# Spectral mixing and normalization, then modulated deformable convolution with residual

A Trainium2 kernel in raw Bass, and a series of changes to it. Each change is traced through the code, then its result is given.

The kernel adds a spectral mixing result to the input images, normalizes it, and passes it through a modulated deformable 3 by 3 convolution with a residual, four images of 32 channels per group. The convolution works on pairs of rows in a software pipeline: in step N, VectorE, ScalarE and GpSimd build hat weights in `HT` from offsets in `U`. GpSimd multiplies them into `prod`, VectorE transposes each of six rounds into `PT`, and TensorE expands them into `pE`, which ScalarE and VectorE copy into `A`. TensorE then multiplies `A` with the transposed image strips `XT` into `pV`, and the samples go through `VS` and `v2` to the convolution in `pM`. Double buffers selected by `q` and counting semaphores such as `prod_done`, `pt_done`, `e_done` and `v_done` order the engines, and a gather path is used only when the size of an offset exceeds `REACH`.

## The inputs

The reference program's inputs, by name, type and shape:

~~~text
x: float32 [8, 32, 128, 128]
L0_conv_w_x_r: float32 [32, 32, 16]
L0_conv_w_x_i: float32 [32, 32, 16]
L0_conv_w_y_r: float32 [32, 32, 16]
L0_conv_w_y_i: float32 [32, 32, 16]
L0_conv_mix_w: float32 [32, 32]
L0_conv_mix_b: float32 [32]
L1_conv_w_om: float32 [27, 32, 3, 3]
L1_conv_b_om: float32 [27]
L1_conv_weight: float32 [32, 32, 3, 3]
L1_conv_bias: float32 [32]
~~~

## The kernel

This version passes the check below. Parts that the changes do not touch are left out, as marked.

~~~python
import concourse.bass as bass
from concourse import mybir
from contextlib import ExitStack
fp32 = mybir.dt.float32
fp16 = mybir.dt.float16
i32 = mybir.dt.int32
u32 = mybir.dt.uint32
ALU = mybir.AluOpType
ACT = mybir.ActivationFunctionType
AX = mybir.AxisListType
C = 32
H = W = 128
IPG = 4
P = IPG * C
HW = H * W
MODES = 16
KS = 3
TAPS = KS * KS
REACH = 2
NSH = 2 * REACH + 1
REG_R, REG_C = 8, 16
TILE_R, TILE_C = 2, 8
TOP, LEFT = 3, 4
PADR = TOP + H + TOP
PADC = LEFT + W + LEFT
NT = W // TILE_C
NPAIR = H // TILE_R
PX = TILE_R * W
OMC = 3 * TAPS
OMG = IPG * C
SQ = NSH * NSH
BLK = 32
QUADS = P // BLK
ROUNDS = KS * TILE_R
RB = IPG * KS
RPX = RB * BLK
RW = QUADS * RPX
SLOT = IPG * NT
YXM = 3 * ROUNDS // TILE_R * RB
VGROUPS = [(0, 1, 2), (3, 4, 5), (6, 7, 8), (9, 10, 11), (12, 13), (14, 15)]
TAPC = TAPS * TILE_R * TILE_C
OM_AT, OMT_AT, CONV_AT = 0, 1, 4
T_AT = (1, 2, 3, 5)
HATS_AT = 2
V_ACT = (1, 1, 1, 0, 1, 1)
UNROLL = 2
NV2 = IPG * KS
BN_EPS = 1e-5
XCH = 512
NXC = HW // XCH
RPC = XCH // W
LOADS = 8
XHR = 8
def v_count(act, gi):
    return sum(1 for a in V_ACT[:gi] if a == act)
VN = [v_count(0, len(VGROUPS)), v_count(1, len(VGROUPS))]
def build(nc, g_count, x, wxr, wxi, wyr, wyi, mixt, mixb, womt, bom, wct, biasc,
          dft, inv, ident_d, perm, sel, cols, gtab, out):
    ctx = ExitStack()
    with ctx:
        def sb(name, shape, dt=fp32):
            return ctx.enter_context(nc.sbuf_tensor(name, shape, dt))
        def pb(name, shape, dt=fp32):
            return ctx.enter_context(nc.psum_tensor(name, shape, dt))
        def sem(name):
            return ctx.enter_context(nc.semaphore(name))
        x1_d = nc.dram_tensor("x1_scratch", (g_count * P, HW), fp32, kind="Internal").ap()
        xh_d = nc.dram_tensor("xh_scratch", (g_count * P, PADR * PADC), fp32, kind="Internal").ap()
        xt_d = nc.dram_tensor("xt_scratch", (g_count * IPG * HW, C), fp32, kind="Internal").ap()
        AW = ROUNDS * RW
        VW = NT * TAPC
        UW = TILE_R * 2 * TAPS * IPG * NSH
        OMW = IPG * TILE_R * PADC
# ... lines 74 to 76 left out
        X = [big[:, g * HW:(g + 1) * HW] for g in range(g_count)]
        A, VS, XT = areas[0:2], areas[2:4], areas[4:6]
        PT = areas[6].rearrange("p (s n) -> p s n", s=2)
        U = areas[7].rearrange("p (i m k) -> p i m k", i=TILE_R, k=NSH)
        HT = areas[8].rearrange("p (s i m k) -> p s i m k", s=2, i=TILE_R, k=NSH)
# ... lines 82 to 121 left out
        def take(rows, n, dt=fp32):
            t = big[0:rows, at[0]:at[0] + n]
            at[0] += n
            return t if dt == fp32 else t.bitcast(dt)
# ... lines 126 to 226 left out
        OWN = 31
        NCONST = 9
        NBLOCK = 4 * IPG + 2 * KS
        N_XH = H // XHR
        PAIRS = g_count * NPAIR
        LOADROWS = H // LOADS
        LOADCH = NXC // LOADS
        def wait(eng, s, v):
            if not (isinstance(v, int) and v <= 0):
                eng.wait_ge(s, v)
        def steps(eng, step):
            def peeled(first, end):
                for N in range(first, end):
                    step(N, N % 2, [0 <= N - k < PAIRS for k in range(4)], lambda n: divmod(n, NPAIR))
            peeled(0, 4)
            for g in range(g_count):
                first, loops = g * NPAIR + 4, (NPAIR - 5) // UNROLL
                with eng.Fori(0, loops) as j:
                    for q in range(UNROLL):
                        step(j * UNROLL + (first + q), q % 2, [True] * 4,
                             lambda n, g=g: (g, n - g * NPAIR))
                peeled(first + loops * UNROLL, (g + 1) * NPAIR + (4 if g + 1 < g_count else 3))
        def evacuate(q, gi):
            tiles = VGROUPS[gi]
            n = len(tiles)
            dst = VS[q].rearrange("p (k t n) -> p t k n", k=KS, t=NT)[:, tiles[0]:tiles[0] + n]
            return dst, pV[gi % 2][:, 0:n * TAPC].rearrange("p (t k n) -> p t k n", t=n, k=KS)
        def expanded(q, r, h):
            src = pE[:, h * 1024:(h + 1) * 1024].rearrange("p (a n) -> p n a", a=2)[:, 0:RPX, :]
            src = src.rearrange("p (j n) a -> p n a j", j=2)
            return A[q][:, r * RW + h * (RW // 2):r * RW + (h + 1) * (RW // 2)] \
                .rearrange("p (n a j) -> p n a j", a=2, j=2), src
        def rounds(on, N, q, r, ahead):
            if r + ahead < ROUNDS:
                return (N - 1, 1 - q, r + ahead) if on[1] else None
            return (N, q, r + ahead - ROUNDS) if on[0] else None
        block = ctx.enter_context(nc.Block())
        @block.sync
        def _(sp):
            def load_images(g):
                xg = x[g * IPG:(g + 1) * IPG].rearrange("b c h w -> (b c) (h w)")
                for i in range(LOADS):
                    lo, hi = i * LOADROWS * W, (i + 1) * LOADROWS * W
                    sp.dma_start(X[g][:, lo:hi], xg[:, lo:hi]).then_inc(x_ld[g][i], 16)
            sp.dma_start(ident[:, :], ident_d).then_inc(ident_ld, 16)
            load_images(0)
            for dst, src in ((dft_s[:, :], dft), (inv_s[:, :], inv),
                             (wsp[:, 0, :], wxr.rearrange("c o f -> c (o f)")),
                             (wsp[:, 1, :], wxi.rearrange("c o f -> c (o f)")),
                             (wsp[:, 2, :], wyr.rearrange("c o f -> c (o f)")),
                             (wsp[:, 3, :], wyi.rearrange("c o f -> c (o f)")),
                             (cols_s[:, :], cols),
                             (perm_s[:, :], perm), (sel_s[:, :, :], sel)):
                sp.dma_start(dst, src).then_inc(const_ld, 16)
            for g in range(1, g_count):
                load_images(g)
# ... lines 283 to 312 left out
            def load_window(n, q, place):
                g, local = place(n)
                wait(sp, strips_done, n - 1)
                src = local * (TILE_R * PADC)
                sp.dma_start(win[:, q, :, :].rearrange("p a b -> p (a b)"),
                             xh_d[g * P:(g + 1) * P, bass.ds(src, REG_R * PADC)]).then_inc(win_ld[q], 16)
                wait(sp, om_done, n - 1)
                for ky in range(KS):
                    rows = xh_d[g * P:(g + 1) * P, bass.ds(src + (TOP - 1 + ky) * PADC, TILE_R * PADC)]
                    sp.dma_start(wino[ky * C:(ky + 1) * C, q, :, :, :].rearrange("c b r x -> c b (r x)"),
                                 rows.rearrange("(b c) n -> c b n", b=IPG)).then_inc(wino_ld[q], 16)
            def step(N, q, on, place):
                if isinstance(N, int) and N == 0:
                    load_window(0, 0, place)
                if not isinstance(N, int) or N + 1 < PAIRS:
                    load_window(N + 1, 1 - q, place)
                if on[3]:
                    g, local = place(N - 3)
                    sp.wait_ge(out_ready, N - 2)
                    sp.dma_start(out[g * P:(g + 1) * P, bass.ds(local * PX, PX)], outs[:, 1 - q, :]) \
                        .then_inc(out_st[1 - q], 16)
                if on[1]:
                    g, local = place(N - 1)
                    wait(sp, out_ready, N - 2)
                    sp.dma_start(x1r[:, 1 - q, :], x1_d[g * P:(g + 1) * P, bass.ds(local * PX, PX)]) \
                        .then_inc(x1_ld[1 - q], 16)
                if on[2]:
                    sp.wait_ge(v_act, (N - 1) * VN[1])
                    sp.wait_ge(v_dve, (N - 1) * VN[0])
                    wait(sp, conv_done, N - 2)
                    for b in range(IPG):
                        for ky in range(KS):
                            sp.dma_start(v2[ky * C:(ky + 1) * C, b, :, :].rearrange("c k n -> c (k n)"),
                                         VS[q][b * C:(b + 1) * C, ky * KS * PX:(ky + 1) * KS * PX]) \
                                .then_inc(v2_ld, 16)
# ... lines 348 to 352 left out
            with sp.If(far > 0):
# ... lines 354 to 369 left out
                for i in range(images):
                    m = g_sem[i // IPG]
                    at0 = (i % IPG) * H
                    with sp.Fori(0, H) as y:
# ... lines 374 to 377 left out
                        sp.wait_ge(m["out"], y + (at0 + 1))
                        sp.nop(nofuse=True)
                        sp.dma_start(out[i * C:(i + 1) * C, bass.ds(y * W, W)], g_out).then_inc(m["store"], 16)
                        sp.wait_ge(m["store"], (y + (at0 + 1)) * 16)
                        sp.nop(nofuse=True)
        @block.gpsimd
        def _(pool):
            for t in (mwb[:, :], wom[:, :, :], bom_s[:, :], zero[:, :], stg[:, :, :, :],
                      reach[:, :, :], prod[:, :, :, :]):
                last = nc.gpsimd.memset(t, 0.0)
            last.then_inc(zeroed, 1)
            def step(N, q, on, place):
                for r in range(ROUNDS):
                    ahead = rounds(on, N, q, r, 2)
                    if ahead:
                        n, qn, rn = ahead
                        i, ky = rn % TILE_R, rn // TILE_R
                        if rn == 0:
                            pool.wait_ge(hats_done, n + 1)
                        wait(pool, pt_done, n * ROUNDS + rn - 1)
                        pool.nop(nofuse=True)
                        o = ky * RB
                        hy = HT[:, qn, i, o:o + RB, :].rearrange("p m (s o) -> p m s o", o=1)
                        hx = HT[:, qn, i, TAPS * IPG + o:TAPS * IPG + o + RB, :] \
                            .rearrange("p m (o s) -> p m o s", o=1)
                        nc.gpsimd.tensor_tensor(
                            prod[:, rn % 2, :, 0:SQ].rearrange("p m (a b) -> p m a b", a=NSH),
                            hy.to_broadcast([P, RB, NSH, NSH]), hx.to_broadcast([P, RB, NSH, NSH]),
                            ALU.mult).then_inc(prod_done, 1)
                    if on[1] and r == 0:
                        n = N - 1
                        pool.wait_ge(win_ld[1 - q], (n - (1 - q)) * 8 + 16)
                        wait(pool, t_done, n * 4)
                        pool.nop(nofuse=True)
                        nc.gpsimd.tensor_copy(strips[:, :, :, :].rearrange("p s r x -> p r s x"),
                                              win[:, 1 - q, :, :].rearrange("p r (s x) -> p r s x", x=TILE_C))                             .then_inc(strips_done, 1)
                    if on[0] and r == HATS_AT:
                        h = HT[:, q, :, :, :].rearrange("p i m k -> p (i m k)")
                        pool.wait_ge(abs_done, N + 1)
                        pool.nop(nofuse=True)
                        nc.gpsimd.tensor_scalar(h, U.rearrange("p i m k -> p (i m k)"), -1.0, 1.0,
                                                ALU.mult, ALU.add).then_inc(lin_done, 1)
                        pool.wait_ge(lin_done, 2 * N + 1)
                        pool.nop(nofuse=True)
                        nc.gpsimd.tensor_scalar(h, h, 0.0, None, ALU.max).then_inc(lin_done, 1)
                        pool.wait_ge(lin_done, 2 * N + 2)
                        pool.wait_ge(msk_done, N + 1)
                        pool.nop(nofuse=True)
                        hy = HT[:, q, :, 0:TAPS * IPG, :]
                        m = msk[:, :, :].rearrange("p i (m o) -> p i m o", o=1)
                        nc.gpsimd.tensor_tensor(hy, hy, m.to_broadcast([P, TILE_R, TAPS * IPG, NSH]),
                                                ALU.mult).then_inc(hats_done, 1)
            steps(pool, step)
            pool.wait_ge(flag_set, 1)
            far = pool.value_load(flag_i[0:1, 0:1], min_val=0, max_val=1)
            with pool.If(far > 0):
                pool.wait_ge(g_ready, 1)
                for i in range(images):
                    m = g_sem[i // IPG]
                    at0 = (i % IPG) * H
                    with pool.Fori(0, H) as y:
                        pool.wait_ge(m["idx"], y + (at0 + 1))
                        pool.nop(nofuse=True)
                        for k in range(4 * TAPS):
                            nc.gpsimd.indirect_dma_start(
                                out=g_val[:, k * C:(k + 1) * C], out_offset=None, in_=xt_d,
                                in_offset=bass.IndirectOffsetOnAxis(ap=g_idx[:, k:k + 1], axis=0)) \
                                .then_inc(g_gather[i][k // TAPS], 16)
                        pool.wait_ge(m["valT"], y + (at0 + 1))
                        pool.nop(nofuse=True)
        @block.scalar
        def _(act):
            act.wait_ge(const_ld, 16 * NCONST)
            def deviation(g, n):
                act.wait_ge(aggr, n * g_count + g + 1)
                nc.scalar.activation(col1[:, g, 5 * n:5 * n + 1], mv[:, g, 1:2], ACT.Sqrt,
                                     bias=cols_s[:, 3:4]).then_inc(sd_done, 1)
            for g in range(g_count):
                deviation(g, 0)
            act.wait_ge(zeroed, 1)
            def normalize(g, j, q):
                nc.scalar.activation(
                    stg[:, q, :, LEFT:LEFT + W],
                    X[g][:, bass.ds(j * (2 * XHR * W) + q * XHR * W, XHR * W)]
                    .rearrange("p (a b) -> p a b", b=W),
                    ACT.Identity, bias=col1[:, g, 7:8], scale=col1[:, g, 6:7]).then_inc(xh_done, 1)
            for g in range(g_count):
                deviation(g, 1)
# ... lines 466 to 477 left out
            def step(N, q, on, place):
                for r in range(ROUNDS):
                    if on[1]:
                        act.wait_ge(e_done, (N - 1) * ROUNDS + (r + 1))
                        if r == 0:
                            wait(act, v_done, (N - 2) * len(VGROUPS))
                        nc.scalar.activation(*expanded(1 - q, r, 0), ACT.Copy).then_inc(e_act, 1)
                    if on[0] and r == OM_AT:
                        act.wait_ge(om_done, N + 1)
                        wait(act, omT_done, N)
                        nc.scalar.activation(
                            om_s[:, :].rearrange("p (i j t) -> p i j t", i=TILE_R, t=NT),
                            pM[:, 0:PX].rearrange("p (i t j) -> p i j t", i=TILE_R, t=NT),
                            ACT.Identity, bias=bom_s[:, 0:1]).then_inc(om_act, 1)
                    if on[0] and r == OMT_AT + 1:
                        u = U.rearrange("p i m k -> p (i m k)")
                        act.wait_ge(sub_done, N + 1)
                        nc.scalar.activation(u, u, ACT.Abs).then_inc(abs_done, 1)
                    if on[2] and V_ACT[r]:
                        act.wait_ge(v_done, (N - 2) * len(VGROUPS) + (r + 1))
                        if v_count(1, r) == 0:
                            wait(act, v2_ld, (N - 3) * (16 * NV2))
                        nc.scalar.activation(*evacuate(q, r), ACT.Copy).then_inc(v_act, 1)
                    if on[0] and r == OMT_AT:
                        act.wait_ge(omT_done, N + 1)
                        wait(act, hats_done, N)
                        nc.scalar.activation(
                            msk[:, :, :],
                            pM[:, 0:PX].rearrange("p (i m) -> p i m", i=TILE_R)[:, :, 2 * TAPS * IPG:3 * TAPS * IPG],
                            ACT.Sigmoid).then_inc(msk_done, 1)
                    if on[1] and r in T_AT:
                        k = T_AT.index(r)
                        act.wait_ge(t_done, (N - 1) * 4 + (k + 1))
                        if k == 0:
                            wait(act, v_done, (N - 3) * len(VGROUPS) + len(VGROUPS))
                        nc.scalar.activation(XT[1 - q][:, k * 512:(k + 1) * 512], pR[:, :],
                                             ACT.Copy).then_inc(xt_done, 1)
# ... lines 515 to 525 left out
        def _(dve):
            own = [0]
            def link(ins):
                own[0] += 1
                ins.then_inc(dve_own, 1)
                dve.wait_ge(dve_own, own[0])
            for g in range(g_count):
                for i in range(LOADS):
                    dve.wait_ge(x_ld[g][i], 16)
                    with dve.Fori(i * LOADCH, (i + 1) * LOADCH) as k:
                        part = X[g][:, bass.ds(k * XCH, XCH)]
                        nc.vector.tensor_reduce(sums[:, g, 0, bass.ds(k * RPC, RPC)],
                                                part.rearrange("p (a b) -> p a b", b=W), AX.X, ALU.add)
                        nc.vector.bn_stats(stats[:, bass.ds(k, 1), :].rearrange("p a b -> p (a b)"),
                                           part).then_inc(stats_done, 1)
# ... lines 541 to 546 left out
            for g in range(g_count):
# ... lines 548 to 555 left out
                nc.vector.tensor_scalar(hats[:, g, :, :], sums[:, g, :, :], col1[:, g, 3:4],
                                        col1[:, g, 2:3], ALU.mult, ALU.add).then_inc(hat_done, 1)
                dve.wait_ge(blocks_ld, 16 * NBLOCK)
                nc.vector.scalar_tensor_tensor(out=wm[:, g, :], in0=mwb[:, :], scalar=col1[:, g, 1:2],
                                               in1=ident[:, :], op0=ALU.mult, op1=ALU.add).then_inc(hat_done, 1)
            for g in range(g_count):
                dve.wait_ge(hatT_done, g + 1)
# ... lines 563 to 586 left out
            for g in range(g_count):
                link(nc.vector.tensor_tensor(col1[:, g, 4:5], pR[:, g:g + 1], mixb_s[:, :], ALU.add))
                nc.vector.tensor_scalar(xx[:, g, 0, :], pM[:, g * 2 * H:g * 2 * H + H], col1[:, g, 4:5],
                                        None, ALU.add)
                link(nc.vector.tensor_copy(xx[:, g, 1, :], pM[:, g * 2 * H + H:g * 2 * H + 2 * H]))
            for g in range(g_count):
                with dve.Fori(0, NXC // 2) as j:
                    for q in range(2):
                        k = j * 2 + q
                        dve.wait_ge(mix_done, k + (g * NXC + 1))
                        for r in range(RPC):
                            row = j * (2 * RPC) + (q * RPC + r)
                            last = nc.vector.scalar_tensor_tensor(
                                out=X[g][:, bass.ds(j * (2 * XCH) + (q * XCH + r * W), W)],
                                in0=pD[q][:, r * W:(r + 1) * W], scalar=xx[:, g, 0, bass.ds(row, 1)],
                                in1=xx[:, g, 1, :], op0=ALU.add, op1=ALU.add)
                        last.then_inc(x1_rows, 1)
                        dve.wait_ge(x1_rows, k + (g * NXC + 1))
# ... lines 605 to 611 left out
                link(nc.vector.reciprocal(col1[:, g, 6:7], col1[:, g, 5:6]))
                nc.vector.scalar_tensor_tensor(out=col1[:, g, 7:8], in0=mv[:, g, 0:1], scalar=-1.0,
                                               in1=col1[:, g, 6:7], op0=ALU.mult, op1=ALU.mult).then_inc(norm1, 1)
            dve.wait_ge(x1_st, 16 * LOADS * g_count)
            dve.wait_ge(xh_done, N_XH * g_count)
            def turn(n, rn):
                dve.wait_ge(prod_done, n * ROUNDS + (rn + 1))
                wait(dve, e_done, n * ROUNDS + (rn - 1))
                nc.vector.transpose(PT[:, rn % 2, :], prod[:, rn % 2, :, :].rearrange("p m k -> p (m k)")) \
                    .then_inc(pt_done, 1)
            def step(N, q, on, place):
                for r in range(ROUNDS):
                    if on[1]:
                        dve.wait_ge(e_done, (N - 1) * ROUNDS + (r + 1))
                        if r == 0:
                            wait(dve, v_done, (N - 2) * len(VGROUPS))
                        nc.vector.tensor_copy(*expanded(1 - q, r, 1)).then_inc(e_dve, 1)
                    ahead = rounds(on, N, q, r, 1)
                    if ahead:
                        n, qn, rn = ahead
                        turn(n, rn)
                    if on[0] and r == OMT_AT:
                        dve.wait_ge(msk_done, N + 1)
                        wait(dve, lin_done, 2 * N)
                        wait(dve, reach_done, N)
                        off = pM[:, 0:PX].rearrange("p (i m) -> p i m", i=TILE_R)[:, :, 0:2 * TAPS * IPG]
                        shape = [P, TILE_R, 2 * TAPS * IPG, NSH]
                        grid = cols_s[:, 4:4 + NSH].rearrange("p (a b k) -> p a b k", a=1, b=1)
                        nc.vector.tensor_tensor(U,
                                                off.rearrange("p i (m o) -> p i m o", o=1).to_broadcast(shape),
                                                grid.to_broadcast(shape), ALU.subtract).then_inc(sub_done, 1)
                    if on[0] and r == HATS_AT:
                        dve.wait_ge(abs_done, N + 1)
                        nc.vector.tensor_tensor(reach[:, :, :], U[:, :, :, REACH], reach[:, :, :],
                                                ALU.max).then_inc(reach_done, 1)
                    if on[2] and not V_ACT[r]:
                        dve.wait_ge(v_done, (N - 2) * len(VGROUPS) + (r + 1))
                        if v_count(0, r) == 0:
                            wait(dve, v2_ld, (N - 3) * (16 * NV2))
                        nc.vector.tensor_copy(*evacuate(q, r)).then_inc(v_dve, 1)
                    if on[3] and r == CONV_AT:
                        n = N - 3
                        dve.wait_ge(conv_done, n + 1)
                        dve.wait_ge(x1_ld[1 - q], (n - (1 - q)) * 8 + 16)
                        m = (n - (1 - q)) * 8
                        if not (isinstance(m, int) and m == 0):
                            dve.wait_ge(out_st[1 - q], m)
                        nc.vector.scalar_tensor_tensor(out=outs[:, 1 - q, :], in0=pM[:, PX:2 * PX],
                                                       scalar=bias_s[:, 0:1], in1=x1r[:, 1 - q, :],
                                                       op0=ALU.add, op1=ALU.add).then_inc(out_ready, 1)
            steps(dve, step)
            dve.wait_ge(reach_done, NPAIR * g_count)
            link(nc.vector.tensor_reduce(rmax[:, :], reach[:, :, :].rearrange("p a b -> p (a b)"), AX.X, ALU.max))
            nc.vector.tensor_tensor(rmax[:, :], rmax[:, :], cols_s[:, 2:3], ALU.min).then_inc(reach_col, 1)
            dve.wait_ge(reach_row, 1)
            link(nc.vector.tensor_reduce(flag[:, 0:1], pM[0:1, 0:P], AX.X, ALU.max))
            link(nc.vector.tensor_scalar(flag[:, 1:2], flag[:, 0:1], float(REACH), None, ALU.is_gt))
            nc.vector.tensor_copy(flag_i[:, :], flag[:, 1:2]).then_inc(flag_set, 1)
            dve.wait_ge(flag_set, 1)
            far = dve.value_load(flag_i[0:1, 0:1], min_val=0, max_val=1)
            with dve.If(far > 0):
# ... lines 673 to 677 left out
                def v4(t):
                    return t.rearrange("p (a d k) -> p a d k", a=2, d=2)
                for i in range(images):
                    m = g_sem[i // IPG]
                    at0 = (i % IPG) * H
                    with dve.Fori(0, H) as y:
                        done = [0]
                        def chain(ins):
                            done[0] += 1
                            ins.then_inc(m["own"], 1)
                            dve.wait_ge(m["own"], y * OWN + (at0 * OWN + done[0]))
# ... lines 689 to 719 left out
                        chain(last)
                        v.tensor_scalar(g_idx, g_fidx, float(i * HW), None, ALU.add).then_inc(m["idx"], 1)
                        for n in range(4):
                            dve.wait_ge(g_gather[i][n], (y + 1) * (16 * TAPS))
# ... lines 724 to 737 left out
                        v.scalar_tensor_tensor(out=g_out, in0=pV[0][0:C, 0:W], scalar=bias_s[0:C, 0:1], in1=g_x1,
                                               op0=ALU.add, op1=ALU.add).then_inc(m["out"], 1)
        @block.tensor
        def _(pe):
            mm = nc.tensor.matmul
            pe.wait_ge(ident_ld, 16)
            for g in range(g_count):
                def add_rows(k, start, stop):
                    return mm(pD[g][:, :], ident[:, :], X[g][:, bass.ds(k * XCH, XCH)], start=start, stop=stop)
                for i in range(LOADS):
# ... lines 748 to 754 left out
                    with pe.Fori(lo, hi) as k:
                        add_rows(k, False, False)
                add_rows(NXC - 1, False, True).then_inc(colsum_done, 1)
            pe.wait_ge(const_ld, 16 * NCONST)
            for g in range(g_count):
# ... lines 760 to 797 left out
            def mix(g, j, q):
                mm(pD[q][:, :], wm[:, g, :], X[g][:, bass.ds(j * (2 * XCH) + q * XCH, XCH)],
                   start=True, stop=True).then_inc(mix_done, 1)
            for g in range(g_count):
                first = 0
# ... lines 803 to 810 left out
            pe.wait_ge(blocks_ld, 16 * NBLOCK)
            def expand(n, rn):
                pe.wait_ge(pt_done, n * ROUNDS + (rn + 1))
                wait(pe, e_act, n * ROUNDS + rn)
                wait(pe, e_dve, n * ROUNDS + rn)
                i, ky = rn % TILE_R, rn // TILE_R
                for ox in range(KS + 1):
                    slots = [(kx, ox - kx) for kx in range(KS - 1, -1, -1) if 0 <= ox - kx < 2]
                    for u in range(QUADS):
                        part = slice(u * BLK, (u + 1) * BLK)
                        src = PT[part, rn % 2, :].rearrange("p (b m) -> p b m", b=IPG)
                        dst = pE[:, u * 512:u * 512 + RPX]
                        at = [(KS - 1 - kx) * BLK + j * NT for kx, j in slots]
                        to = [j * KS * SLOT + kx * SLOT for kx, j in slots]
                        if len(slots) == 1:
                            rhs = src[:, :, at[0]:at[0] + NT]
                            o = dst[:, to[0]:to[0] + SLOT]
                        else:
                            e = to[1] - to[0]
                            rhs = PT[part, rn % 2, :].rearrange("p (b h m) -> p h b m", b=IPG, h=2)
                            rhs = rhs[:, :, :, at[0]:at[0] + NT]
                            o = dst[:, to[0]:to[0] + 2 * e].rearrange("p (h n) -> p h n", h=2)[:, :, 0:SLOT]
                        last = mm(o, sel_s[part, (i + ky) * (KS + 1) + ox, :], rhs, start=True, stop=True)
                last.then_inc(e_done, 1)
            def step(N, q, on, place):
                for r in range(ROUNDS):
                    if on[1]:
                        expand(N - 1, r)
                    if on[2]:
                        n = N - 2
                        tiles = VGROUPS[r]
                        if r == 0:
                            pe.wait_ge(e_act, n * ROUNDS + ROUNDS)
                            pe.wait_ge(e_dve, n * ROUNDS + ROUNDS)
                            pe.wait_ge(xt_done, n * 4 + 4)
                        before = r - 2 if r >= 2 else len(VGROUPS) - 2 + r
                        a = V_ACT[before]
                        wait(pe, (v_dve, v_act)[a], (n if r >= 2 else n - 1) * VN[a] + v_count(a, before) + 1)
                        av = A[q].rearrange("p (m n j) -> p n m j", n=SLOT, j=4)
                        for t in tiles:
                            o = (t - tiles[0]) * TAPC
                            for b in range(IPG):
                                last = mm(pV[r % 2][b * C:(b + 1) * C, o:o + TAPC],
                                          XT[q][:, t * P + b * C:t * P + (b + 1) * C],
                                          av[:, b * NT + t, :, :], start=True, stop=True)
                        last.then_inc(v_done, 1)
                    if on[0] and r == OM_AT:
                        wait(pe, sub_done, N)
                        wait(pe, msk_done, N)
                        wait(pe, out_ready, N - 3)
                        pe.wait_ge(wino_ld[q], (N - q) * (8 * KS) + 16 * KS)
                        for kx in range(KS):
                            x0 = LEFT - 1 + kx
                            for b in range(IPG):
                                last = mm(pM[b * C:(b + 1) * C, 0:PX], wom[:, kx, :],
                                          wino[0:KS * C, q, b, :, x0:x0 + W],
                                          start=(kx == 0), stop=(kx == KS - 1))
                        last.then_inc(om_done, 1)
                    if on[3] and r == CONV_AT:
                        n = N - 3
                        pe.wait_ge(v2_ld, (n + 1) * (16 * NV2))
                        wait(pe, out_ready, n)
                        if on[0]:
                            pe.wait_ge(sub_done, N + 1)
                            pe.wait_ge(msk_done, N + 1)
                        for kx in range(KS):
                            for b in range(IPG):
                                last = mm(pM[b * C:(b + 1) * C, PX:2 * PX]
                                          .rearrange("p (i t j) -> p t i j", i=TILE_R, t=NT), wc[:, kx, :],
                                          v2[:, b, :, :].rearrange("p k n -> p (k n)")
                                          .rearrange("p (m k j) -> p m k j", k=KS, j=4)[:, :, kx, :],
                                          start=(kx == 0), stop=(kx == KS - 1))
                        last.then_inc(conv_done, 1)
                    if on[0] and r == OMT_AT:
                        pe.wait_ge(om_act, N + 1)
                        for i in range(TILE_R):
                            last = mm(pM[:, i * P:(i + 1) * P], om_s[:, i * W:(i + 1) * W], perm_s[:, :],
                                      start=True, stop=True)
                        last.then_inc(omT_done, 1)
                    if on[1] and r in T_AT:
                        n = N - 1
                        t4 = T_AT.index(r)
                        wait(pe, xt_done, n * 4 + t4)
                        if t4 == 0:
                            pe.wait_ge(strips_done, n + 1)
# ... lines 896 to 907 left out
            with pe.If(far > 0):
# ... lines 909 to 913 left out
                for i in range(images):
                    m = g_sem[i // IPG]
                    at0 = (i % IPG) * H
                    with pe.Fori(0, H) as y:
                        pe.wait_ge(m["load"], (y + (at0 + 1)) * 32)
                        for t in range(TAPS):
                            ky, kx = divmod(t, KS)
                            x0 = LEFT - 1 + kx
                            last = mm(pR[:, 0:OMC], g_win[:, ky, x0:x0 + W], g_wom[:, t, :],
                                      start=(t == 0), stop=(t == TAPS - 1))
# ... lines 924 to 934 left out
def constants():
    import numpy as np
    a = {}
    h = np.arange(H)
    f = np.arange(MODES)
    ang = 2 * np.pi * ((h[:, None] * f[None, :]) % H) / H
    a["dft"] = np.concatenate([np.cos(ang), -np.sin(ang)], 1).astype(np.float32)
    wgt = np.where(f == 0, 1.0, 2.0)[:, None] / H
    a["inv"] = np.concatenate([wgt * np.cos(ang.T), -wgt * np.sin(ang.T)], 0).astype(np.float32)
    a["inv"][MODES] = 0.0
    a["ident"] = np.eye(P, dtype=np.float32)
    cols = np.zeros((P, 4 + NSH), np.float32)
    cols[:, 2] = 3e38
    cols[:, 3] = BN_EPS
    cols[:, 4:] = np.arange(NSH) - REACH
    a["cols"] = cols
    perm = np.zeros((P, P), np.float32)
    for f in range(3):
        for k in range(TAPS):
            ky, kx = divmod(k, KS)
            for b in range(IPG):
                perm[b * C + f * TAPS + k, f * TAPS * IPG + ky * RB + b * KS + KS - 1 - kx] = 1
    a["perm"] = perm
    sel = np.zeros((QUADS, BLK, TILE_R + KS - 1, KS + 1, REG_C // TILE_C, REG_R, TILE_C), np.float32)
    for u in range(QUADS):
# ... lines 960 to 967 left out
    a["gtab"] = np.concatenate([np.broadcast_to(k // KS - 1.0, (P, TAPS)),
                                (k % KS - 1.0)[None, :] + np.arange(W)[:, None],
                                np.broadcast_to(np.arange(H) * 1.0, (P, H))], 1).astype(np.float32)
    return a
def kernel(x, L0_conv_w_x_r, L0_conv_w_x_i, L0_conv_w_y_r, L0_conv_w_y_i, L0_conv_mix_w, L0_conv_mix_b,
# ... lines 973 to 991 left out
    args = [nc.dram_tensor("in_" + k, arrays[k].shape, mybir.dt.from_np(arrays[k].dtype),
                           kind="ExternalInput").ap() for k in names]
    out = nc.dram_tensor("out", (n * C, HW), fp32, kind="ExternalOutput").ap()
# ... lines 995 to 998 left out
~~~

## The check

Each version is built for the chip and then run in the instruction-level simulator with its race detector on. The run must end, and the outputs must be finite and agree with the reference within bounds. A version can fail by a data race (a PSUM bank conflict among them), a semaphore race, a deadlock, NaN or inf, wrong values, a read of memory that it has not written, or a refusal by the build. The simulator fills memory that was never written with NaN and refuses most reads of bytes that still belong to an earlier tile.

## Change 1, to the kernel above

~~~diff
--- before.py
+++ after.py
@@ -252,10 +252,9 @@
             dst = VS[q].rearrange("p (k t n) -> p t k n", k=KS, t=NT)[:, tiles[0]:tiles[0] + n]
             return dst, pV[gi % 2][:, 0:n * TAPC].rearrange("p (t k n) -> p t k n", t=n, k=KS)
         def expanded(q, r, h):
-            src = pE[:, h * 1024:(h + 1) * 1024].rearrange("p (a n) -> p n a", a=2)[:, 0:RPX, :]
-            src = src.rearrange("p (j n) a -> p n a j", j=2)
+            src = pE[:, h * 1024:(h + 1) * 1024].rearrange("p (a n) -> p a n", a=2)[:, :, 0:RPX]
             return A[q][:, r * RW + h * (RW // 2):r * RW + (h + 1) * (RW // 2)] \
-                .rearrange("p (n a j) -> p n a j", a=2, j=2), src
+                .rearrange("p (a n j) -> p a n j", a=2, j=2), src.rearrange("p a (j n) -> p a n j", j=2)
         def rounds(on, N, q, r, ahead):
             if r + ahead < ROUNDS:
                 return (N - 1, 1 - q, r + ahead) if on[1] else None
@@ -493,6 +492,10 @@
                         u = U.rearrange("p i m k -> p (i m k)")
                         act.wait_ge(sub_done, N + 1)
                         nc.scalar.activation(u, u, ACT.Abs).then_inc(abs_done, 1)
+                        act.wait_ge(abs_done, N + 1)
+                        wait(act, prod_done, (N - 1) * ROUNDS)
+                        nc.scalar.activation(HT[:, q, :, :, :].rearrange("p i m k -> p (i m k)"), u, ACT.Relu,
+                                             bias=cols_s[:, 1:2], scale=-1.0).then_inc(lin_done, 1)
                     if on[2] and V_ACT[r]:
                         act.wait_ge(v_done, (N - 2) * len(VGROUPS) + (r + 1))
                         if v_count(1, r) == 0:
@@ -621,18 +624,18 @@
                     .then_inc(pt_done, 1)
             def step(N, q, on, place):
                 for r in range(ROUNDS):
+                    ahead = rounds(on, N, q, r, 1)
+                    if ahead:
+                        n, qn, rn = ahead
+                        turn(n, rn)
                     if on[1]:
                         dve.wait_ge(e_done, (N - 1) * ROUNDS + (r + 1))
                         if r == 0:
                             wait(dve, v_done, (N - 2) * len(VGROUPS))
                         nc.vector.tensor_copy(*expanded(1 - q, r, 1)).then_inc(e_dve, 1)
-                    ahead = rounds(on, N, q, r, 1)
-                    if ahead:
-                        n, qn, rn = ahead
-                        turn(n, rn)
                     if on[0] and r == OMT_AT:
                         dve.wait_ge(msk_done, N + 1)
-                        wait(dve, lin_done, 2 * N)
+                        wait(dve, lin_done, N)
                         wait(dve, reach_done, N)
                         off = pM[:, 0:PX].rearrange("p (i m) -> p i m", i=TILE_R)[:, :, 0:2 * TAPS * IPG]
                         shape = [P, TILE_R, 2 * TAPS * IPG, NSH]
@@ -846,7 +849,7 @@
                         before = r - 2 if r >= 2 else len(VGROUPS) - 2 + r
                         a = V_ACT[before]
                         wait(pe, (v_dve, v_act)[a], (n if r >= 2 else n - 1) * VN[a] + v_count(a, before) + 1)
-                        av = A[q].rearrange("p (m n j) -> p n m j", n=SLOT, j=4)
+                        av = A[q].rearrange("p (m n j) -> p n m j", n=SLOT, j=2)
                         for t in tiles:
                             o = (t - tiles[0]) * TAPC
                             for b in range(IPG):
@@ -878,7 +881,7 @@
                                 last = mm(pM[b * C:(b + 1) * C, PX:2 * PX]
                                           .rearrange("p (i t j) -> p t i j", i=TILE_R, t=NT), wc[:, kx, :],
                                           v2[:, b, :, :].rearrange("p k n -> p (k n)")
-                                          .rearrange("p (m k j) -> p m k j", k=KS, j=4)[:, :, kx, :],
+                                          .rearrange("p (m k j) -> p m k j", k=KS, j=2)[:, :, kx, :],
                                           start=(kx == 0), stop=(kx == KS - 1))
                         last.then_inc(conv_done, 1)
                     if on[0] and r == OMT_AT:
@@ -944,6 +947,7 @@
     a["inv"][MODES] = 0.0
     a["ident"] = np.eye(P, dtype=np.float32)
     cols = np.zeros((P, 4 + NSH), np.float32)
+    cols[:, 1] = 1.0
     cols[:, 2] = 3e38
     cols[:, 3] = BN_EPS
     cols[:, 4:] = np.arange(NSH) - REACH
~~~

The change reorders `A` so that column pairs stay contiguous, adds a ScalarE `Relu` into `HT` that increments `lin_done` while leaving GpSimd's hat instructions, and moves `turn` ahead of VectorE's copy. Two things are to be checked: whether every wait on `lin_done` names a count that only the intended writes can have reached, and whether `expanded`, `av` and the `v2` view agree on element order.

Three instructions per step carry `.then_inc(lin_done, 1)`: the ScalarE `Relu` and GpSimd's two `tensor_scalar` calls. GpSimd still waits for `2 * N + 1` and `2 * N + 2`, so at N = 0 the counts 1 and 2 can be made up with or without the `Relu`.

GpSimd's first write of `h`, which is `HT[:, 0, :, :, :]`, stands before both of those waits and the only wait in front of it is `pool.wait_ge(abs_done, N + 1)`. The `Relu` is released by the same count, through `act.wait_ge(abs_done, N + 1)`; its `prod_done` wait is skipped because the value is negative. GpSimd therefore follows the `Abs` but not the `Relu`, and both write the same 720 elements unordered. On a chip a late `Relu` could also land after the mask multiplication, since GpSimd's own two increments reach 2.

The element order agrees: `expanded` writes (r, h, a, kx, slot, j), `av` with `j=2` takes m over (r, h, a, kx), and the `v2` view takes m over (t, i, h, a). The data race in `HT` decides.

Verdict: it fails with a data race.

Result: the version failed with a data race.

~~~text
RaceCondition: Single-core race (core 0)
WRITE(big) without proper synchronization with prior op WRITE(big) which is Activation instruction #40, but this WRITE is only synchronized with Activation instructions through #39.
Prior Instruction I-2801 : ACT Activation wait:S[abs_done]>=1 out=[dt.float32@big_set+28624:[[32768, 128], [1, 720]]] in=[dt.float32@big_set+27904:[[32768, 128], [1, 720]], dt.float32@cols_s_set+1:[[9, 128], [1, 1]], -1, 0] func=ActivationFunctionType.Relu  update:S[lin_done]++1
[cut]
~~~

## Change 2, to the kernel above

~~~diff
--- before.py
+++ after.py
@@ -252,10 +252,9 @@
             dst = VS[q].rearrange("p (k t n) -> p t k n", k=KS, t=NT)[:, tiles[0]:tiles[0] + n]
             return dst, pV[gi % 2][:, 0:n * TAPC].rearrange("p (t k n) -> p t k n", t=n, k=KS)
         def expanded(q, r, h):
-            src = pE[:, h * 1024:(h + 1) * 1024].rearrange("p (a n) -> p n a", a=2)[:, 0:RPX, :]
-            src = src.rearrange("p (j n) a -> p n a j", j=2)
+            src = pE[:, h * 1024:(h + 1) * 1024].rearrange("p (a n) -> p a n", a=2)[:, :, 0:RPX]
             return A[q][:, r * RW + h * (RW // 2):r * RW + (h + 1) * (RW // 2)] \
-                .rearrange("p (n a j) -> p n a j", a=2, j=2), src
+                .rearrange("p (a n j) -> p a n j", a=2, j=2), src.rearrange("p a (j n) -> p a n j", j=2)
         def rounds(on, N, q, r, ahead):
             if r + ahead < ROUNDS:
                 return (N - 1, 1 - q, r + ahead) if on[1] else None
@@ -412,15 +411,7 @@
                         nc.gpsimd.tensor_copy(strips[:, :, :, :].rearrange("p s r x -> p r s x"),
                                               win[:, 1 - q, :, :].rearrange("p r (s x) -> p r s x", x=TILE_C))                             .then_inc(strips_done, 1)
                     if on[0] and r == HATS_AT:
-                        h = HT[:, q, :, :, :].rearrange("p i m k -> p (i m k)")
-                        pool.wait_ge(abs_done, N + 1)
-                        pool.nop(nofuse=True)
-                        nc.gpsimd.tensor_scalar(h, U.rearrange("p i m k -> p (i m k)"), -1.0, 1.0,
-                                                ALU.mult, ALU.add).then_inc(lin_done, 1)
-                        pool.wait_ge(lin_done, 2 * N + 1)
-                        pool.nop(nofuse=True)
-                        nc.gpsimd.tensor_scalar(h, h, 0.0, None, ALU.max).then_inc(lin_done, 1)
-                        pool.wait_ge(lin_done, 2 * N + 2)
+                        pool.wait_ge(lin_done, N + 1)
                         pool.wait_ge(msk_done, N + 1)
                         pool.nop(nofuse=True)
                         hy = HT[:, q, :, 0:TAPS * IPG, :]
@@ -493,6 +484,10 @@
                         u = U.rearrange("p i m k -> p (i m k)")
                         act.wait_ge(sub_done, N + 1)
                         nc.scalar.activation(u, u, ACT.Abs).then_inc(abs_done, 1)
+                        act.wait_ge(abs_done, N + 1)
+                        wait(act, prod_done, (N - 1) * ROUNDS)
+                        nc.scalar.activation(HT[:, q, :, :, :].rearrange("p i m k -> p (i m k)"), u, ACT.Relu,
+                                             bias=cols_s[:, 1:2], scale=-1.0).then_inc(lin_done, 1)
                     if on[2] and V_ACT[r]:
                         act.wait_ge(v_done, (N - 2) * len(VGROUPS) + (r + 1))
                         if v_count(1, r) == 0:
@@ -621,6 +616,10 @@
                     .then_inc(pt_done, 1)
             def step(N, q, on, place):
                 for r in range(ROUNDS):
+                    ahead = rounds(on, N, q, r, 1)
+                    if ahead:
+                        n, qn, rn = ahead
+                        turn(n, rn)
                     if on[1]:
                         dve.wait_ge(e_done, (N - 1) * ROUNDS + (r + 1))
                         if r == 0:
@@ -846,7 +845,7 @@
                         before = r - 2 if r >= 2 else len(VGROUPS) - 2 + r
                         a = V_ACT[before]
                         wait(pe, (v_dve, v_act)[a], (n if r >= 2 else n - 1) * VN[a] + v_count(a, before) + 1)
-                        av = A[q].rearrange("p (m n j) -> p n m j", n=SLOT, j=4)
+                        av = A[q].rearrange("p (m n j) -> p n m j", n=SLOT, j=2)
                         for t in tiles:
                             o = (t - tiles[0]) * TAPC
                             for b in range(IPG):
@@ -878,7 +877,7 @@
                                 last = mm(pM[b * C:(b + 1) * C, PX:2 * PX]
                                           .rearrange("p (i t j) -> p t i j", i=TILE_R, t=NT), wc[:, kx, :],
                                           v2[:, b, :, :].rearrange("p k n -> p (k n)")
-                                          .rearrange("p (m k j) -> p m k j", k=KS, j=4)[:, :, kx, :],
+                                          .rearrange("p (m k j) -> p m k j", k=KS, j=2)[:, :, kx, :],
                                           start=(kx == 0), stop=(kx == KS - 1))
                         last.then_inc(conv_done, 1)
                     if on[0] and r == OMT_AT:
@@ -944,6 +943,7 @@
     a["inv"][MODES] = 0.0
     a["ident"] = np.eye(P, dtype=np.float32)
     cols = np.zeros((P, 4 + NSH), np.float32)
+    cols[:, 1] = 1.0
     cols[:, 2] = 3e38
     cols[:, 3] = BN_EPS
     cols[:, 4:] = np.arange(NSH) - REACH
~~~

The change reorders `A`, moves the hat computation from GpSimd to a ScalarE `Relu` that increments `lin_done`, and adds a `turn` call at the head of VectorE's round. Two things are to be checked: whether VectorE's `2 * N` wait on `lin_done` matches the increments made per step, and whether each round is transposed into `PT` once, with `pt_done` counting rounds as its waiters assume.

Only the `Relu` increments `lin_done`, once per step, after an `Abs` that waits for `sub_done` at N + 1. VectorE holds `wait(dve, lin_done, 2 * N)` in front of the subtraction that increments `sub_done`. At N = 1 it asks for 2 with one increment made, and the second needs the subtraction behind that wait. VectorE would stop there for good, in round 1 of step 1.

In step 0 only `on[0]` holds, so `rounds(on, N, q, r, 1)` first returns a round at r = 5: n = 0, rn = 0. Both blocks then call `turn(0, 0)`, with no copy between them since `on[1]` is false. Each call waits for `prod_done` at 1, skips its `e_done` wait at -1, and transposes into `PT[:, 0, :]`.

The second wait is already met and nothing makes VectorE wait for the first transpose. The Trainium skill (VectorE: DVE Perf Modes) says the gap between VectorE ops is no data-visibility fence. Two unordered writes of `PT` are a race, met in step 0, before the block in step 1. Doubled `pt_done` counts also release TensorE early.

Verdict: it fails with a data race.

Result: the version failed with a data race.

~~~text
RaceCondition: Single-core race (core 0)
WRITE(big) without proper synchronization with prior op WRITE(big) which is DVE instruction #508, but this WRITE is only synchronized with DVE instructions through #506.
Prior Instruction I-4527 : DVE StreamTranspose wait:S[prod_done]>=1 out=[dt.float32@big_set+27136:[[32768, 128], [1, 384]]] in=[dt.float32@prod_set:[[768, 128], [1, 384]]]  update:S[pt_done]++1
Current Instruction I-4529 : DVE StreamTranspose wait:S[prod_done]>=1 out=[dt.float32@big_set+27136:[[32768, 128], [1, 384]]] in=[dt.float32@prod_set:[[768, 128], [1, 384]]]  update:S[pt_done]++1
~~~

## Change 3, to the kernel above

~~~diff
--- before.py
+++ after.py
@@ -632,8 +632,7 @@
                         turn(n, rn)
                     if on[0] and r == OMT_AT:
                         dve.wait_ge(msk_done, N + 1)
-                        wait(dve, lin_done, 2 * N)
-                        wait(dve, reach_done, N)
+                        wait(dve, prod_done, (N - 1) * ROUNDS)
                         off = pM[:, 0:PX].rearrange("p (i m) -> p i m", i=TILE_R)[:, :, 0:2 * TAPS * IPG]
                         shape = [P, TILE_R, 2 * TAPS * IPG, NSH]
                         grid = cols_s[:, 4:4 + NSH].rearrange("p (a b k) -> p a b k", a=1, b=1)
~~~

The change replaces VectorE's waits on `lin_done` and `reach_done` before the subtraction into `U` with one wait on `prod_done`. Two things are to be checked: whether `prod_done` at `(N - 1) * ROUNDS` implies that GpSimd has finished reading the previous step's `U`, and whether VectorE's accesses to `U` and `reach` in successive steps stay ordered without the wait on `reach_done`.

At round 1 of a step N of at least 1, `turn(N - 1, 2)` stands before the subtraction and waits for `prod_done` at (N - 1) * 6 + 3. The new wait asks for (N - 1) * 6, which is less, and is skipped at N = 1. GpSimd's product for round 0 of step N - 1 waits for `hats_done` at N. The mask multiplication behind that count was issued after `lin_done` reached 2 * N, so both `tensor_scalar` calls of step N - 1, the reader of `U` included, had finished.

VectorE's maximum reads `U[:, :, :, REACH]` at r = 2 of step N - 1. At r = 5 VectorE issues, behind it in its in-order queue, `turn(N - 1, 0)`, whose `pt_done` releases `expand(N - 1, 0)`, and VectorE waits for that `e_done` at round 0 of step N, before the subtraction.

The next maximum waits for `abs_done` at N + 1, whose `Abs` waited for this subtraction. `U` and `reach` stay ordered.

Verdict: it passes the check.

Result: the version passed the check.

## Change 4, to the kernel above

~~~diff
--- before.py
+++ after.py
@@ -252,10 +252,9 @@
             dst = VS[q].rearrange("p (k t n) -> p t k n", k=KS, t=NT)[:, tiles[0]:tiles[0] + n]
             return dst, pV[gi % 2][:, 0:n * TAPC].rearrange("p (t k n) -> p t k n", t=n, k=KS)
         def expanded(q, r, h):
-            src = pE[:, h * 1024:(h + 1) * 1024].rearrange("p (a n) -> p n a", a=2)[:, 0:RPX, :]
-            src = src.rearrange("p (j n) a -> p n a j", j=2)
+            src = pE[:, h * 1024:(h + 1) * 1024].rearrange("p (a n) -> p a n", a=2)[:, :, 0:RPX]
             return A[q][:, r * RW + h * (RW // 2):r * RW + (h + 1) * (RW // 2)] \
-                .rearrange("p (n a j) -> p n a j", a=2, j=2), src
+                .rearrange("p (a n j) -> p a n j", a=2, j=2), src.rearrange("p a (j n) -> p a n j", j=2)
         def rounds(on, N, q, r, ahead):
             if r + ahead < ROUNDS:
                 return (N - 1, 1 - q, r + ahead) if on[1] else None
@@ -412,15 +411,7 @@
                         nc.gpsimd.tensor_copy(strips[:, :, :, :].rearrange("p s r x -> p r s x"),
                                               win[:, 1 - q, :, :].rearrange("p r (s x) -> p r s x", x=TILE_C))                             .then_inc(strips_done, 1)
                     if on[0] and r == HATS_AT:
-                        h = HT[:, q, :, :, :].rearrange("p i m k -> p (i m k)")
-                        pool.wait_ge(abs_done, N + 1)
-                        pool.nop(nofuse=True)
-                        nc.gpsimd.tensor_scalar(h, U.rearrange("p i m k -> p (i m k)"), -1.0, 1.0,
-                                                ALU.mult, ALU.add).then_inc(lin_done, 1)
-                        pool.wait_ge(lin_done, 2 * N + 1)
-                        pool.nop(nofuse=True)
-                        nc.gpsimd.tensor_scalar(h, h, 0.0, None, ALU.max).then_inc(lin_done, 1)
-                        pool.wait_ge(lin_done, 2 * N + 2)
+                        pool.wait_ge(lin_done, N + 1)
                         pool.wait_ge(msk_done, N + 1)
                         pool.nop(nofuse=True)
                         hy = HT[:, q, :, 0:TAPS * IPG, :]
@@ -493,6 +484,10 @@
                         u = U.rearrange("p i m k -> p (i m k)")
                         act.wait_ge(sub_done, N + 1)
                         nc.scalar.activation(u, u, ACT.Abs).then_inc(abs_done, 1)
+                        act.wait_ge(abs_done, N + 1)
+                        wait(act, prod_done, (N - 1) * ROUNDS)
+                        nc.scalar.activation(HT[:, q, :, :, :].rearrange("p i m k -> p (i m k)"), u, ACT.Relu,
+                                             bias=cols_s[:, 1:2], scale=-1.0).then_inc(lin_done, 1)
                     if on[2] and V_ACT[r]:
                         act.wait_ge(v_done, (N - 2) * len(VGROUPS) + (r + 1))
                         if v_count(1, r) == 0:
@@ -621,18 +616,18 @@
                     .then_inc(pt_done, 1)
             def step(N, q, on, place):
                 for r in range(ROUNDS):
+                    ahead = rounds(on, N, q, r, 1)
+                    if ahead:
+                        n, qn, rn = ahead
+                        turn(n, rn)
                     if on[1]:
                         dve.wait_ge(e_done, (N - 1) * ROUNDS + (r + 1))
                         if r == 0:
                             wait(dve, v_done, (N - 2) * len(VGROUPS))
                         nc.vector.tensor_copy(*expanded(1 - q, r, 1)).then_inc(e_dve, 1)
-                    ahead = rounds(on, N, q, r, 1)
-                    if ahead:
-                        n, qn, rn = ahead
-                        turn(n, rn)
                     if on[0] and r == OMT_AT:
                         dve.wait_ge(msk_done, N + 1)
-                        wait(dve, lin_done, 2 * N)
+                        wait(dve, lin_done, N)
                         wait(dve, reach_done, N)
                         off = pM[:, 0:PX].rearrange("p (i m) -> p i m", i=TILE_R)[:, :, 0:2 * TAPS * IPG]
                         shape = [P, TILE_R, 2 * TAPS * IPG, NSH]
@@ -846,7 +841,7 @@
                         before = r - 2 if r >= 2 else len(VGROUPS) - 2 + r
                         a = V_ACT[before]
                         wait(pe, (v_dve, v_act)[a], (n if r >= 2 else n - 1) * VN[a] + v_count(a, before) + 1)
-                        av = A[q].rearrange("p (m n j) -> p n m j", n=SLOT, j=4)
+                        av = A[q].rearrange("p (m n j) -> p n m j", n=SLOT, j=2)
                         for t in tiles:
                             o = (t - tiles[0]) * TAPC
                             for b in range(IPG):
@@ -878,7 +873,7 @@
                                 last = mm(pM[b * C:(b + 1) * C, PX:2 * PX]
                                           .rearrange("p (i t j) -> p t i j", i=TILE_R, t=NT), wc[:, kx, :],
                                           v2[:, b, :, :].rearrange("p k n -> p (k n)")
-                                          .rearrange("p (m k j) -> p m k j", k=KS, j=4)[:, :, kx, :],
+                                          .rearrange("p (m k j) -> p m k j", k=KS, j=2)[:, :, kx, :],
                                           start=(kx == 0), stop=(kx == KS - 1))
                         last.then_inc(conv_done, 1)
                     if on[0] and r == OMT_AT:
@@ -944,6 +939,7 @@
     a["inv"][MODES] = 0.0
     a["ident"] = np.eye(P, dtype=np.float32)
     cols = np.zeros((P, 4 + NSH), np.float32)
+    cols[:, 1] = 1.0
     cols[:, 2] = 3e38
     cols[:, 3] = BN_EPS
     cols[:, 4:] = np.arange(NSH) - REACH
~~~

The change reorders `A` into contiguous column pairs, moves the hat computation from GpSimd to a ScalarE `Relu` counted by `lin_done`, and places `turn` before VectorE's copy. Two things are to be checked: whether `expanded`, `av` and the `v2` view agree on element order, and whether the waits on `prod_done` and `lin_done` order every overwrite of `HT` and `U` after its last read.

Column pair a, j of bank u = 2h + a in `pE` is stored by `expanded` at r * 1536 + h * 768 + a * 384 + n * 2 + j, with n = kx * 64 + slot. `av` with `n=SLOT, j=2` has 72 values of m over (r, h, a, kx) and picks one slot. As r is ky * 2 + i, `evacuate` splits off ky and leaves `v2` as (t, i, h, a, kx, j). The view with `j=2` selects one kx and leaves (t, i, 4h + 2a + j), the order of `p t i j`.

`HT[:, q]` was last used by the products of step N - 2. The `Relu` waits for `prod_done` at (N - 1) * 6, which counts all six rounds of steps 0 to N - 2. With bias 1.0 and scale -1.0 it writes the clamped hat, and GpSimd waits for `lin_done` at N + 1. VectorE overwrites `U` after `lin_done` and `reach_done` reach N, so the `Relu` and the maximum of step N - 1 have read it.

`turn` ahead of the copy needs only `prod_done` and the previous round's `e_done`, and neither waits for that copy, so it blocks nothing.

Verdict: it passes the check.

Result: the version passed the check.

## Change 5, on top of change 4

~~~diff
--- before.py
+++ after.py
@@ -841,7 +841,7 @@
                         before = r - 2 if r >= 2 else len(VGROUPS) - 2 + r
                         a = V_ACT[before]
                         wait(pe, (v_dve, v_act)[a], (n if r >= 2 else n - 1) * VN[a] + v_count(a, before) + 1)
-                        av = A[q].rearrange("p (m n j) -> p n m j", n=SLOT, j=2)
+                        av = A[q].rearrange("p (m n j) -> p n m j", n=SLOT, j=4)
                         for t in tiles:
                             o = (t - tiles[0]) * TAPC
                             for b in range(IPG):
~~~

The change sets the innermost factor of the `av` view of `A` to 4 instead of 2 in the matmuls that write `pV`. Two things are to be checked: whether `av[:, b * NT + t, :, :]` selects exactly the columns that `expanded` wrote for that image and tile, and whether the resulting column order in `pV` is the one that `evacuate` and the `v2` view assume.

`expanded` places a value at column m' * 128 + slot * 2 + j of `A`, where m' runs over the 72 combinations of (r, h, a, kx), slot is b * 16 + t and j is 0 or 1. The view with `n=SLOT, j=4` has 36 values of m and reads column m * 256 + slot * 4 + j. For slot 1 and m = 0 these are columns 4 to 7, which hold slots 2 and 3 of m' = 0. Slots 0 to 31 reach only even m', and slots 32 to 63 only odd m'. The matmul of tile `t` in image `b` therefore multiplies its `XT` strip by weights of other tiles, often of other images.

Each tile still gets 144 columns of `pV`, so `evacuate` cuts ky at 48 columns and no shape is refused. The `v2` view with `j=2` takes column pair 2m + 1 as m' = 2m + 1. For slots below 32 that pair holds m' = 2m of another slot, so kx, and for some m the pixel, is wrong too.

All of `A` is written and no wait differs, so the convolution sums samples built from foreign weights into wrong values.

Verdict: it gives wrong values.

Result: the version gave wrong values.

~~~text
output 0 (8, 32, 128, 128): relative error 1.133e-01 (under 2e-2 is asked for); farthest at (3, 12, 34, 66): 0.26236310601234436 for -0.7453361749649048
~~~

## Change 6, on top of change 4

~~~diff
--- before.py
+++ after.py
@@ -873,7 +873,7 @@
                                 last = mm(pM[b * C:(b + 1) * C, PX:2 * PX]
                                           .rearrange("p (i t j) -> p t i j", i=TILE_R, t=NT), wc[:, kx, :],
                                           v2[:, b, :, :].rearrange("p k n -> p (k n)")
-                                          .rearrange("p (m k j) -> p m k j", k=KS, j=2)[:, :, kx, :],
+                                          .rearrange("p (m k j) -> p m k j", k=KS, j=4)[:, :, kx, :],
                                           start=(kx == 0), stop=(kx == KS - 1))
                         last.then_inc(conv_done, 1)
                     if on[0] and r == OMT_AT:
~~~

The change sets the innermost factor of the `v2` view in the convolution matmuls to 4 instead of 2. Two things are to be checked: whether index `kx` of that view selects only the columns of that horizontal tap, as laid out by `expanded` and `av`, and whether the selected columns follow the pixel order of the `pM` output view `p t i j`.

In the version it starts from, `expanded` and `av` leave each tile of `pV` as (ky, i, h, a, kx, j) with two values of j. `evacuate` and the copies from `VS` move ky to the partitions, so an image's 768 columns of `v2` are (t, i, h, a, kx, j). Each (t, i, h) owns twelve columns, with taps 0, 0, 1, 1, 2, 2 for a = 0 and the same again for a = 1. The view with `k=KS, j=4` reads column m * 12 + kx * 4 + j. Index 0 gets taps 0, 0, 1, 1; index 1 gets tap 2 of a = 0 and tap 0 of a = 1; index 2 gets taps 1, 1, 2, 2. So `wc[:, kx, :]` is applied to samples of other taps.

The output view `p t i j` expects pixels 4h + 2a + j. The 64 by 4 columns also number 256, so the matmul is accepted. For index 0 and h = 0, pixels 2 and 3 receive the tap 1 samples of pixels 0 and 1.

The three matmuls of each image accumulate these mismatched taps and pixels in `pM`, and `out` takes wrong values.

Verdict: it gives wrong values.

Result: the version gave wrong values.

~~~text
output 0 (8, 32, 128, 128): relative error 1.337e-01 (under 2e-2 is asked for); farthest at (2, 27, 106, 51): -1.6314691305160522 for -2.7931361198425293
~~~

## Change 7, on top of change 4

~~~diff
--- before.py
+++ after.py
@@ -939,7 +939,6 @@
     a["inv"][MODES] = 0.0
     a["ident"] = np.eye(P, dtype=np.float32)
     cols = np.zeros((P, 4 + NSH), np.float32)
-    cols[:, 1] = 1.0
     cols[:, 2] = 3e38
     cols[:, 3] = BN_EPS
     cols[:, 4:] = np.arange(NSH) - REACH
~~~

The change removes the line that fills column 1 of the `cols` constant with 1.0, so that column keeps its value from `np.zeros`. Two things are to be checked: whether `cols_s[:, 1:2]` supplies the bias with which the `Relu` writes the intended hat weights into `HT`, and whether the remaining readers of `cols_s` find the values they need in columns 2, 3 and 4 onward.

`nc.scalar.activation(HT[:, q, :, :, :].rearrange("p i m k -> p (i m k)"), u, ACT.Relu,` takes `bias=cols_s[:, 1:2], scale=-1.0`. The Trainium skill (ScalarE: Activation LUTs) gives an activation as func(scale * in + bias). The preceding `Abs` leaves `u` at zero or above, and column 1 of `cols` is now 0.0 from `np.zeros`. The argument is -|u| for all 720 elements, never positive, so the `Relu` writes zero where the hat 1 - |u| is wanted.

The zeros pass on: the mask multiplication and `hy` times `hx` give zero in `prod`, and `PT`, `pE`, `A`, `pV`, `VS` and `v2` follow. The convolution leaves zero in `pM[:, PX:2 * PX]`, and `outs` becomes `bias_s` plus `x1r`.

Columns 2, 3 and 4 onward are still filled with 3e38, `BN_EPS` and the grid -2 to 2, so the minimum on `rmax`, the `Sqrt` bias and the subtraction are unaffected. `reach` comes from `U`, so zero hats do not bring in the gather path. With offsets within `REACH`, the deformable term is missing from the output.

Verdict: it gives wrong values.

Result: the version gave wrong values.

~~~text
output 0 (8, 32, 128, 128): relative error 1.348e-01 (under 2e-2 is asked for); farthest at (7, 29, 51, 36): 2.069953680038452 for 1.0646356344223022
~~~
